# A change to a kernel

A Trainium2 kernel in raw Bass. Each change is traced through the code before it is run; then its result is given, and at the end why.

## The inputs

The reference program's inputs, by name, type and shape:

~~~text
x: float32 [16, 512, 128]
adj: float32 [512, 512]
L0_gnn_alpha_train: float32 [512]
L0_gnn_w: float32 [128, 128]
L0_gnn_d: float32 [128]
L0_gnn_fc_in_w: float32 [128, 128]
L0_gnn_fc_in_b: float32 [128]
L1_gnn_Wg0: float32 [128, 128]
L1_gnn_bg0: float32 [128]
L1_gnn_Wg1: float32 [128, 128]
L1_gnn_bg1: float32 [128]
L1_gnn_Wih: float32 [4, 512, 128]
L1_gnn_Whh: float32 [4, 512, 128]
L1_gnn_bih: float32 [4, 512]
L1_gnn_bhh: float32 [4, 512]
L2_gnn_W1: float32 [256, 128]
L2_gnn_b1: float32 [256]
L2_gnn_g1: float32 [256]
L2_gnn_be1: float32 [256]
L2_gnn_W2: float32 [128, 256]
L2_gnn_b2: float32 [128]
L2_gnn_g2: float32 [128]
L2_gnn_be2: float32 [128]
L3_gnn_W_lin: float32 [128, 128]
L3_gnn_W_val: float32 [128, 128]
L3_gnn_a: float32 [4, 32]
L3_gnn_W_out: float32 [128, 128]
L3_gnn_src: int32 [256]
L3_gnn_dst: int32 [256]
~~~

## The kernel

This version passes the check below. Parts that the changes do not touch are left out, as marked.

~~~python
import math
from contextlib import ExitStack
import concourse.bass as bass
from concourse import mybir
ALU = mybir.AluOpType
ACT = mybir.ActivationFunctionType
AX = mybir.AxisListType
F32 = mybir.dt.float32
F32R = mybir.dt.float32r
I32 = mybir.dt.int32
P = 128
EPS = 1e-5
# ... lines 13 to 17 left out
QB = 4
# ... lines 19 to 51 left out
def phase_operators(nc, sh, d):
    C, D, N = sh.C, sh.D, sh.N
    with ExitStack() as ctx:
# ... lines 55 to 79 left out
        NE = sh.NE
        K = NE // P
        R = sh.R
# ... lines 83 to 98 left out
        weightb = sb("weightb", [P, K, R])
        weights = sb("weights", [R, NE])
# ... lines 101 to 106 left out
        S = {n: sem(n) for n in names}
        a_in = [sem(f"a_in_{c}") for c in range(C)]
        order = ["wT", *(f"LT{j}" for j in range(C)), "R", "L2T0", "R2", "L2T1", "UA", "R34", "L2T2", "R58", "L2T3",
                 "PERM", "SMALL", "TA", "FR03", "FR47", "FR8", "UB", "L3T0", "TB", "V", "UC", "L3T1", "TC", "LG", "UD",
                 "L3T2", "L3T3", "BIAS"]
        at = {n: i for i, n in enumerate(order)}
        his = [n for n in order if n[:2] in ("LT", "L2", "L3") and n != "LG"]
# ... lines 114 to 127 left out
        def _(sp):
# ... lines 129 to 131 left out
            for k, name in enumerate(("src", "dst")):
# ... lines 133 to 135 left out
            for q in range(sh.NB // QB):
# ... lines 137 to 139 left out
                if q == 0:
                    for k, name in enumerate(("src", "dst")):
# ... lines 142 to 148 left out
        def _(pool):
# ... lines 150 to 162 left out
            for k, value in enumerate(sh.const_values):
# ... lines 164 to 171 left out
        def _(act):
# ... lines 173 to 192 left out
            act.activation(sh.lg[:, :], weights[:, :], ACT.Ln, bias=tiny[0:R, 0:1])
        @block.vector
        def _(dve):
# ... lines 196 to 202 left out
            def split(name):
# ... lines 204 to 248 left out
            for j in range(C):
                split(f"LT{j}")
            copy("R", RP[:, 1, :], bank("R")[:, 0:D])
# ... lines 252 to 256 left out
            split("L2T0")
# ... lines 258 to 269 left out
            split("L2T1")
# ... lines 271 to 278 left out
            split("L2T2")
# ... lines 280 to 290 left out
            split("L2T3")
            copy("PERM", ss[:, :, :], bank("PERM").rearrange("p (j e) -> p j e", j=2))
            copy("SMALL", sh.sc[:, :], bank("SMALL")[:, 0:K])
# ... lines 294 to 310 left out
            split("L3T0")
# ... lines 312 to 314 left out
            for k in range(K):
                ins = dve.tensor_scalar(weightb[:, k, :], ones[:, 0:R], weight[:, k:k + 1], None, ALU.mult)
# ... lines 317 to 320 left out
            split("L3T1")
            vectors_turned(2)
            copy("LG", weights[:, :], bank("LG")[0:R, 0:NE])
# ... lines 324 to 329 left out
            split("L3T2")
# ... lines 331 to 333 left out
            split("L3T3")
            copy("BIAS", sh.bias0[:, :, :], bank("BIAS").rearrange("p (c d) -> p c d", d=D))
        @block.tensor
        def _(pe):
            def begin(name, needs=()):
                upto = max([at[name] - 7] + [at[n] + 1 for n in needs])
                if upto > 0:
                    pe.wait_ge(S["dve_tile"], upto)
# ... lines 342 to 387 left out
            begin("R", ["wT"])
            done(pe.matmul(bank("R")[:, 0:D], wTd[:, :], wT[:, :], start=True, stop=True))
            l_power(2, 0)
            r_power("R2", 1, 1, "R")
# ... lines 392 to 421 left out
            for j in range(NCO):
                sizes.setdefault(rows_of(j)[0], []).append(j)
# ... lines 424 to 433 left out
            for k in range(K):
                ins = pe.matmul(bank("LG")[0:R, 0:NE], weightb[:, k, :], perm[:, k, :], start=(k == 0),
# ... lines 436 to 447 left out
class NormBuffers:
# ... lines 449 to 460 left out
    def apply_on_dve(self, dve, n, b, chunks=None, other=None):
        scale, shift = other or (self.scale, self.shift)
        C = self.sh.C
        for c in range(C) if chunks is None else chunks:
# ... lines 465 to 468 left out
def take_over(nc, sh, later):
    C, D, N, NB, J, NE = sh.C, sh.D, sh.N, sh.NB, sh.J, sh.NE
    bn = {}
    at = [-(-sh.region // 32) * 32]
    def room(name, shape, dt=F32, offset=None):
        t = nc.alloc_sbuf_tensor_at("z_" + name, shape, dt, offset=at[0] if offset is None else offset)
        if offset is None:
# ... lines 476 to 478 left out
    first = later - (NB - QB) * row
# ... lines 480 to 501 left out
    assert at[0] <= first
    sh.free_to = first
    sh.consts_at = first - 5120
    sh.hidden = room("hidden", [P, NB, J, N], offset=first)
# ... lines 506 to 511 left out
def phase_main(nc, sh, d):
    C, D, N, NB = sh.C, sh.D, sh.N, sh.NB
    NQ = NB // QB
    I, F, G, O = range(4)
    with ExitStack() as ctx:
# ... lines 517 to 551 left out
        J, K = sh.J, sh.NE // P
# ... lines 553 to 580 left out
        S = {n: sem("m_" + n) for n in names}
# ... lines 582 to 588 left out
        NS = len(steps)
        NF = sum(t > 0 for _, t, _ in steps)
        HS = sum(t < p_ - 1 for p_, t, _ in steps)
        def first_step(p_):
            return next(k for k in range(NS) if steps[k][0] == p_)
        def end_step(p_):
            return max(k for k in range(NS) if steps[k][0] == p_) + 1
# ... lines 596 to 606 left out
        HF = NS - HS
        def hf_before(k):
            return sum(t == p_ - 1 for p_, t, _ in steps[:k])
        def hs_before(k):
            return sum(t < p_ - 1 for p_, t, _ in steps[:k])
        set_tiles = [("A", j) for j in range(C)] + [("rs", 0), ("WI", 2), ("WI", 3), ("WH", 1), ("WH", 2), ("deg", 0), ("WI", 0),
                                                    ("WI", 1), ("WH", 0)]
        NSET = len(set_tiles)
        DEG = set_tiles.index(("deg", 0))
        FIRST_SUMS = set_tiles.index(("rs", 0))
        def turned_before(n):
            return sum(kind in ("A", "WI", "WH") for kind, _ in set_tiles[:n])
        def taps(q, b):
            return [("xt", q, b)] + [("y", q, b, r, c) for r in (1, 2) for c in range(C)]
        def back(q, b):
            return [("b", q, b, c) for c in range(C)] + [("xb", q, b)]
        def giant(kind, q, a):
            return [(kind, q, a, j) for j in (0, 1)] + ([("th", q, a)] if kind == "t" else [])
        def mix(q, b, layer):
            return [("c", q, b, layer, c) for c in range(C)]
        def weigh(q, b, layer):
            return [("v", q, b, layer)] + ([("relu", q, b)] if layer == 0 else [])
        def first_norm(q, a):
            return [("st1", q, a, 0), ("st1", q, a, 1), ("ln1", q, a)]
        def applied(q, b):
            return [("sh1", q, b // 2)] * (b % 2 == 0) + [("ap1", q, b)]
        def split(q, j):
            return [("xs", q, j)]
        def stages(q):
            return [taps(q, 0), split(q, 2), back(q, 0), taps(q, 1), split(q, 3), back(q, 1), giant("t", q, 0),
                    taps(q, 2), giant("s", q, 0), first_norm(q, 0), back(q, 2), applied(q, 0), taps(q, 3),
                    applied(q, 1), split(q, 4), back(q, 3), split(q, 5), giant("t", q, 1), mix(q, 0, 0), mix(q, 1, 0),
                    giant("s", q, 1), weigh(q, 0, 0), first_norm(q, 1), weigh(q, 1, 0), mix(q, 0, 1), applied(q, 2),
                    applied(q, 3), split(q, 6), mix(q, 1, 1), split(q, 7), weigh(q, 0, 1), weigh(q, 1, 1), mix(q, 2, 0),
                    split(q + 1, 0) if q < NQ - 1 else [], mix(q, 3, 0), split(q + 1, 1) if q < NQ - 1 else [],
                    weigh(q, 2, 0), weigh(q, 3, 0), mix(q, 2, 1), mix(q, 3, 1), weigh(q, 2, 1), weigh(q, 3, 1)]
        def norm2(q, b0, b1):
            return [("st2", q, b) for b in range(b0, b1)] + [("ln2", q, b0, b1)]
        def applied2(q, b0, b1):
            return [("sh2", q, b0, b1)] + [("ap2", q, b) for b in range(b0, b1)]
        def aggregated(n):
            return [("a", n, c) for c in range(C)]
        def widened(n):
            return [("w", n, j) for j in range(J)]
        def adjacency():
            return [[("xz", 0), ("dia",), ("at", 0)], [("at", 1), ("ah", 0)], [("ah", 1), ("al", 0), ("at", 2)],
                    [("al", 1), ("at", 3), ("ah", 2)], [("ah", 3), ("wt", 0), ("al", 2)], [("al", 3), ("wt", 1)],
                    [("xz", 1)]]
        def with_adjacency(parts):
            setup, merged = iter(adjacency()), []
            begin_ = parts.index(mix(NQ - 1, 2, 0))
            for n, part in enumerate(parts):
                merged.append(part)
                if n >= begin_ and part:
                    merged.append(next(setup, []))
            return merged + list(setup)
        HELD = 3
        def batch_norm():
            parts = [[("io",)]]
            for n in range(NB - QB - HELD):
                parts += [aggregated(n)] + [[("xz", n + 2)]] + ([widened(n - 1)] if n else [])
                parts += [[("gz", n)]] if n < C else [[("gs", n - C)]] if n < C + K else []
            return parts
        def flat(parts):
            return [item for part in parts for item in part]
        def prologue():
            sets = [("set", n) for n in range(NSET)]
            late = iter(sets[C + 1:])
            parts = [split(0, 0), split(0, 1), taps(0, 0)[:1], sets[0:C], taps(0, 0)[1:], split(0, 2), taps(0, 1),
                     split(0, 3), back(0, 0), [("own", 0)], taps(0, 2), [("own", 1)], back(0, 1), sets[C:C + 1],
                     [next(late)], [("own", 2)], giant("t", 0, 0), taps(0, 3), [("own", 3)],
                     giant("s", 0, 0), first_norm(0, 0), back(0, 2), applied(0, 0), [next(late)]]
            parts += [split(0, 4), applied(0, 1), split(0, 5), back(0, 3), [next(late)], giant("t", 0, 1)]
            rest = stages(0)
            rest = rest[rest.index(giant("t", 0, 1)) + 1:]
            for part in rest:
                parts.append(part)
                if part and part[0][0] in ("v", "s"):
                    parts.append([next(late, None)])
            parts.append(list(late))
            return [item for item in flat(parts) if item is not None] + [("H", 0, 0)]
        WORK = {"xt": 43, "y": 68, "b": 156, "t": 272, "s": 272, "c": 68, "r": 43, "at": 43, "wt": 43, "a": 68, "w": 68}
        def work_of(item):
# ... lines 690 to 695 stand in the diff
        order = prologue()
        for q_ in range(NQ):
# ... lines 698 to 717 stand in the diff
                first_, second_ = halves
                cut_ = next((i + 1 for i, item in enumerate(first_) if item[0] in EVACUATED or item[-1] == C - 1), 0)
                extra = {1: [("r", q_ - 1, 0)], 2: [("r", q_ - 1, 1)], 3: [("r", q_ - 1, 2), ("st2", q_ - 1, 0)],
                         4: [("r", q_ - 1, 3), ("st2", q_ - 1, 1)], 5: [("st2", q_ - 1, 2), ("st2", q_ - 1, 3)],
                         6: [("ln2", q_ - 1, 0, QB)], 7: [("sh2", q_ - 1, 0, QB), ("ap2", q_ - 1, 0)],
                         8: [("ap2", q_ - 1, 1)], 9: [("ap2", q_ - 1, 2)],
                         10: [("ap2", q_ - 1, 3)]}.get(k_, []) if q_ else []
                order += first_[:cut_] + before + first_[cut_:] + [("X", q_, k_)] + second_ + extra + [("L", q_, k_)]
        z_, q_ = NB - QB, NQ - 1
        order += [("r", q_, 0), ("r", q_, 1), ("C", q_, NS - 1)] + aggregated(z_ - 3) + [("xz", z_ - 1)]
        order += norm2(q_, 0, 2) + widened(z_ - 4) + aggregated(z_ - 2) + [("r", q_, 2), ("r", q_, 3)]
        order += applied2(q_, 0, 2) + [("xz", z_)] + widened(z_ - 3) + norm2(q_, 2, 4) + aggregated(z_ - 1)
        order += [("xz", z_ + 1)] + widened(z_ - 2) + widened(z_ - 1) + applied2(q_, 2, 4) + aggregated(z_)
        order += [("xz", z_ + 2)] + aggregated(z_ + 1) + [("xz", z_ + 3)] + widened(z_) + aggregated(z_ + 2)
        order += widened(z_ + 1) + aggregated(z_ + 3) + widened(z_ + 2) + widened(z_ + 3)
        ring, high = {}, {}
        for item_ in order:
            kind_ = item_[0]
            if kind_ in EVACUATED:
                name_ = item_
            elif kind_ == "a" and item_[2] == C - 1:
                name_ = item_[:2]
            elif kind_ in ("y", "c") and item_[4] == C - 1:
                name_ = item_[:4]
            else:
                continue
            ring[name_] = len(ring)
            if kind_ in ("xt", "y", "b", "a", "w") or name_ == ("wt", 0) or kind_ == "c" and item_[3] == 1:
                high[name_] = len(high)
        norms = [item_[1:] for item_ in order if item_[0] == "ln2"]
        mixes = [name for name in ring if name[0] == "c"]
        def mixed(q, b, layer):
            return mixes.index(("c", q, b, layer)) % BABY
        def bank(n):
            return sh.psum[:, 4 + n % 4, :]
        def y_of(q, b):
            return ypair[b % 2 if q == 0 else 0]
        def xs_reader(q, j):
            if j < 2:
                return ring["c", q - 1, QB - 2 + j, 0] if q else None
            return ring["y", q, j - 2, 2] if j < QB + 2 else ring["c", q, j - QB - 2, 0]
        def powers_used(eng):
            eng.wait_ge(S["ring_free"], ring["s", NQ - 1, QB // 2 - 1, 1] + 1)
        def set_target(kind, j, part):
            if kind == "A":
                return AT[part][:, j, :]
            return WI[:, j % 2, part, :, :] if kind == "WI" else WH[:, part, :, :]
        def bank_like(n, kind):
            o = sh.psum[:, n % 4, :]
            return o if kind == "A" else o.rearrange("p (g h) -> p g h", g=4)
        def by_pair(o):
            return o.rearrange("p (c b d) -> p c b d", c=2, b=2)
        def chunks(j):
            return slice(2 * j, 2 * j + 2)
        def pair_rows(q, a):
            n = QB * q + 2 * a
            return slice(n, n + 2)
        block = ctx.enter_context(nc.Block())
        @block.sync
        def _(sp):
            sp.dma_start(Wg0[:, :], d["L1_gnn_Wg0"]).then_inc(S["g_in"], 16)
            sp.dma_start(Wg1, d["L1_gnn_Wg1"]).then_inc(S["g_in"], 16)
            sp.dma_start(bg0, d["L1_gnn_bg0"].rearrange("(o h) -> o h", o=1).broadcast_to([P, D]))\
                .then_inc(S["g_in"], 16)
            sp.dma_start(bg1[:, :], d["L1_gnn_bg1"].rearrange("(h o) -> h o", o=1)).then_inc(S["g_in"], 16)
            sp.dma_start(wih[:, :, :].rearrange("p k (g h) -> p k g h", g=4),
                         d["L1_gnn_Wih"].rearrange("k (g p) h -> p k g h", p=P)).then_inc(S["w_in"], 16)
            sp.dma_start(whh[:, 0:MAX_SKIP - 1, :].rearrange("p k (g h) -> p k g h", g=4),
                         d["L1_gnn_Whh"][1:MAX_SKIP].rearrange("k (g p) h -> p k g h", p=P))\
                .then_inc(S["w_in"], 16)
            sp.dma_start(bi[:, :, :], d["L1_gnn_bih"].rearrange("k (g p) -> p k g", p=P)).then_inc(S["b_in"], 16)
            sp.dma_start(bh[:, :, :], d["L1_gnn_bhh"].rearrange("k (g p) -> p k g", p=P)).then_inc(S["b_in"], 16)
            def spilled(kind, j):
                return spill[j if kind == "WI" else MAX_SKIP + j]
            def slot(kind, j):
                if kind == "WI":
                    return WI[:, j % 2, :, :, :].rearrange("p a g h -> p (a g h)").bitcast(F32)
                return WH[:, :, :, :].rearrange("p a g h -> p (a g h)").bitcast(F32)
            for n, (kind, j) in enumerate(set_tiles):
                if kind == "deg":
# ... lines 798 to 809 left out
            def batch_norm_loads():
# ... lines 811 to 819 left out
                for k, name in enumerate(("W_lin", "W_val", "W_out")):
                    sp.dma_start(bn["aw"][:, k, :], d[f"L3_gnn_{name}"]).then_inc(S["aw_in"], 16)
                for k, name in enumerate(("b", "g", "be")):
# ... lines 823 to 828 left out
            for q in range(NQ):
                sp.wait_ge(gate_mm[O], NS * q + end_step(1))
                load("WI", 2)
                sp.wait_ge(gate_mm[O], NS * q + end_step(2))
                load("WI", 3)
                load("WH", 1)
                sp.wait_ge(gate_mm[O], NS * q + end_step(3))
# ... lines 836 to 840 left out
                if q < NQ - 1:
                    sp.wait_ge(gate_mm[O], NS * q + end_step(4))
# ... lines 843 to 845 left out
        def _(pe):
# ... lines 847 to 974 left out
            def from_input(q, k):
# ... lines 976 to 982 left out
                pe.wait_ge(S["xs_done"], NS * q + k + 1)
                for gate in gates_of(t):
                    per = NF if gate == F else NS
# ... lines 986 to 1001 left out
            for item in order:
# ... lines 1003 to 1032 left out
        def _(act):
# ... lines 1034 to 1043 left out
            def split_x(q, j):
                if xs_reader(q, j) is not None:
# ... lines 1046 to 1077 left out
            def split_h(q, k):
# ... lines 1079 to 1082 left out
                elif t == 0:
                    last = max(i for i in range(k) if steps[i][0] == p_ - 1
                               and (steps[i][2] == s if p_ > 2 else steps[i][2] // 2 == s))
                    act.wait_ge(S["h_done"], HF * q + hf_before(last) + 1)
                wait(act, gate_mm[O], NS * q + k - 1)
                act.activation(like(xh[:, s % 2, :], p_, n), hv, ACT.Copy).then_inc(S["x_hi"], 1)
            def lstm(q, k):
# ... lines 1090 to 1093 left out
                for gate in gates_of(t):
                    per = NF if gate == F else NS
# ... lines 1096 to 1099 left out
                    else:
                        wait(act, S["c_done"], NS * q + k)
# ... lines 1102 to 1104 left out
            def cell_tanh(q, k):
                p_, t, s = steps[k]
                n = view(p_, t, s, q)[1]
                act.wait_ge(S["c_done"], NS * q + k + 1)
# ... lines 1109 to 1139 left out
            for item in order:
# ... lines 1141 to 1178 left out
        def _(dve):
# ... lines 1180 to 1288 left out
            def apply_second(q, b):
                made = next(i for i, (q_, b0, b1) in enumerate(norms) if q_ == q and b0 <= b < b1)
# ... lines 1291 to 1336 left out
            def source_mask(k):
                if k == 0:
                    dve.wait_ge(S["iota_done"], 1)
                dve.tensor_scalar(sh.GsT[:, k, :], bn["iota"][:, :], sh.sc[:, k:k + 1], None, ALU.is_equal)
            def lstm(q, k):
# ... lines 1342 to 1344 left out
                def gate_is_there(gate):
                    per = NF if gate == F else NS
# ... lines 1347 to 1358 left out
            def hidden(q, k):
                p_, t, s = steps[k]
                hv, n = view(p_, t, s, q)
                dve.wait_ge(S["tanh_done"], NS * q + k + 1)
# ... lines 1363 to 1401 left out
            for item in order:
# ... lines 1403 to 1466 left out
        def _(pool):
# ... lines 1468 to 1500 left out
            def split_h(q, k):
                p_, t, s = steps[k]
                hv, n = view(p_, t, s, q)
                pool.wait_ge(S["x_hi"], NS * q + k + 1)
# ... lines 1505 to 1510 left out
            for item in order:
# ... lines 1512 to 1530 left out
def phase_batchnorm(nc, sh, d):
    C, D, N, NB = sh.C, sh.D, sh.N, sh.NB
    NP, NQ = NB // 2, NB // QB
    J = d["L2_gnn_W1"].shape[0] // P
    with ExitStack() as ctx:
# ... lines 1536 to 1541 left out
        R, NE, NH, DH = sh.R, sh.NE, *d["L3_gnn_a"].shape
        ss = sh.ss
        at = [sh.consts_at]
# ... lines 1545 to 1549 left out
        pf, pr = sh.pf, sh.pr = tuple(kept(name, [R, NE]) for name in ("pf", "pr"))
        same = sh.same = kept("same", [P, NE // P, NE])
        wide = sh.wide = kept("wide", [P, 2 * R - NH])
        bsc = sh.bsc = kept("bsc", [P, J + 1])
        bsh = sh.bsh = kept("bsh", [P, J + 1])
        ne = sb("ne", [R, NE])
# ... lines 1556 to 1560 left out
        S = {n: sem("b_" + n) for n in names}
# ... lines 1562 to 1567 left out
        def _(pe):
            def second(i, last):
# ... lines 1570 to 1579 left out
        def _(act):
            def second(i, last):
# ... lines 1582 to 1590 left out
        def _(dve):
# ... lines 1592 to 1606 left out
                    .then_inc(S["bn_done"], 1)
                dve.wait_ge(S["bn_done"], k + 1)
            def second_stats(n):
                dve.wait_ge(S["o_out"], n + 1)
                dve.bn_stats(st2[:, 0, bass.ds(n, 1), :], O2[:, bass.ds(n, 1), :]).then_inc(S["ost_done"], 1)
            def second(i, last):
                for b in range(QB):
                    n = QB * i + b
                    dve.wait_ge(S["o_mm"], n + 1)
                    dve.tensor_scalar(O2[:, bass.ds(n, 1), :], sh.psum[:, 4 + b, :], par2[:, 0, 0:1], None, ALU.add)\
                        .then_inc(S["o_out"], 1)
                    if not isinstance(i, int) or n >= 1:
                        second_stats(n - 1)
            def edge_constants():
                dve.wait_ge(S["wide0"], 1)
                dve.wait_ge(S["acol_in"], 16)
                for h in range(NH):
                    rows = slice(h * DH, (h + 1) * DH)
                    dve.tensor_copy(wide[rows, R - NH + h:R - NH + h + 1], acol[rows, 0:1])
                for k in range(NE // P):
                    dve.tensor_scalar(same[:, k, :], ss[:, 0, :], sh.sc[:, k:k + 1], None, ALU.is_equal)
                link(dve.tensor_tensor(ne[:, 1:NE], ss[0:R, 0, 1:NE], ss[0:R, 0, 0:NE - 1], ALU.not_equal))
                dve.tensor_scalar(pf[:, 1:NE], ne[:, 1:NE], LOWEST, None, ALU.mult)
                dve.tensor_scalar(pr[:, 0:NE - 1], ne[:, 1:NE], LOWEST, None, ALU.mult)
                dve.memset(pf[:, 0:1], LOWEST)
                dve.memset(pr[:, NE - 1:NE], LOWEST)
            batch_norm(list(range(J)), 0)
            edge_constants()
            peeled(dve, NQ, second)
            second_stats(NB - 1)
            dve.wait_ge(S["ost_done"], NB)
            batch_norm([J], 1)
        @block.gpsimd
        def _(pool):
            def batch_norm(cols, k):
                pool.wait_ge(S["bmv_done"], k + 1)
                n = cols.stop - cols.start
                pool.tensor_tensor(bsc[:, cols], bmv[:, cols, 1], sh.const[:, sh.EPS, 0:n], ALU.add).then_inc(S["bve"], 1)
                pool.wait_ge(S["bve"], k + 1)
                pool.tensor_tensor(bsc[:, cols], bsc[:, cols], sh.const[:, sh.ROOT, 0:n], ALU.pow).then_inc(S["brstd"], 1)
            pool.memset(wide[:, :], 0.0).then_inc(S["wide0"], 1)
            batch_norm(slice(0, J), 0)
            batch_norm(slice(J, J + 1), 1)
def phase_attention(nc, sh, d, out):
    C, D, N, NB = sh.C, sh.D, sh.N, sh.NB
    NE = sh.NE
    K = NE // P
    NH, DH = d["L3_gnn_a"].shape
    NQ = NB // QB
    R = sh.R
    AHEAD, BEHIND = 5, 9
    with ExitStack() as ctx:
        sb, sem = allocators(nc, ctx)
        GZ, GsT, WT, lg = sh.GZ, sh.GsT, sh.aWT, sh.lg
        pf, pr, same, wide = sh.pf, sh.pr, sh.same, sh.wide
        UV = sb("aUV", [P, NB, 2 * NE])
        V = UV[:, :, NE:2 * NE].rearrange("p n (k d) -> p n k d", k=K)
        XH = sb("aXH", [P, 2, N], F32R)
        XL = sb("aXL", [P, 2, N], F32R)
        assert nc.sbuf_base <= sh.consts_at
        sb("constants", [P, (sh.free_to - nc.sbuf_base) // 4])
        Z = sb("aZ", [P, QB, N])
        Y = sb("aY", [P, QB, N])
        lr = sb("lr", [P, QB, NE])
        sco = sb("sco", [R, NQ, NE])
        s1 = sb("s1", [R, NQ, NE])
        s2 = sb("s2", [R, NQ, NE])
        exT = sb("exT", [P, NQ, K * R])
        inverse = sb("inverse", [P, NQ, K * R])
        aT = sb("aT", [P, K, NB, NH])
        va = sb("va", [P, QB, K, D])
        vah = sb("vah", [P, QB, K, D], F32R)
        val = sb("val", [P, QB, K, D], F32R)
        norms = [(sb(f"n{k}work", [P, 3, NB * C]), sb(f"n{k}scale", [P, NB * C]), sb(f"n{k}shift", [P, NB * C]))
                 for k in (3, 4)]
        assert nc.sbuf_base <= sh.outputs_at
        O2, tmp = sh.outputs, sh.A
        norm = sh.norm
        names = ("z_done", "pe_dve", "dve_free", "pe_act", "act_free", "sc_mm", "own", "var3", "root3", "shift3",
                 "var4", "root4", "shift4", "x3_dve", "x3_act", "xh_done", "xl_done", "lr_done", "sc_done", "sd_done", "ex_done",
# ... lines 1687 to 1693 stand in the diff
                    ("sh3", 1), ("ap3", 1), ("xs", 1), ("p3", 2), ("T", 3), ("s3", 3)]
        def slot(k):
            t, m = k + AHEAD, k - BEHIND
            g, part = divmod(k - 6, QB)
            softmax = part if 0 <= g < NQ else None
            closing = False
            ready = [i for i, (b0, b1) in enumerate(GROUPS3) if b1 == t and k > 1] + [2] * (k == 0) + [3] * (k == 1)
            items = [("p3", i) for i in ready if i > 2]
            if 0 <= m + 1 < NB:
                items += [("vh", m + 1)]
            if k == 0:
                items += [("z", t)]
            if t + 1 < NB:
                items += [("z", t + 1)]
            if 0 <= k - 2 < NB:
                items += [("lr", k - 2)]
            if softmax == 0:
                items += [("sc", g), ("mx", g), ("df", g)]
            if 0 <= m - 2 < NB:
                items += [("R", m - 2)]
            if 0 <= m + 1 < NB:
                items += [("vl", m + 1)]
            if softmax == 0 and closing:
                items += [("ex", g)]
            if 0 <= m - 2 < NB:
                items += [("s4", m - 2)] + [("v4", i) for i, (b0, b1) in enumerate(GROUPS4) if b1 == m - 1]
            if k < NB:
                items += [("G", k)]
            if k == 0:
                items += [("T", t - 1)]
            if t < NB:
                items += [("T", t)]
            if 4 <= k + 2 < NB:
                items += [("xs", k + 2)]
            if softmax == 0 and not closing:
                items += [("ex", g)]
            if 0 <= k - 1 < NB:
                items += [("U", k - 1)]
            if softmax == 1 and not closing:
                items += [("at", g), ("ec", g)]
            items += [("sh3", i) for i in ready]
            items += [("ap3", n) for n in ((2,), (3, 4))[k] if n < NB] if k < 2 else [("ap3", k + 3)] * (k + 3 < NB)
            if k < 2:
                items += [("xs", k + 2)]
            if k == 0:
                items += [("s3", t - 1), ("v3", 3)]
            if t < NB:
                items += [("s3", t)] + [("v3", i) for i, (b0, b1) in enumerate(GROUPS3) if b1 == t + 1]
            if 0 <= m < NB:
                items += [("S", m)]
            if 0 <= k - 2 < NB:
                items += [("W", k - 2)]
            if softmax == 1 and not closing:
                items += [("dn", g)]
            if 0 <= m - 1 < NB:
                items += [("P", m - 1)]
            if softmax == 0 and closing:
                items += [("at", g), ("ec", g), ("dn", g)]
            if 0 <= m + 2 < NB:
                items += [("va", m + 2)]
            items += [("p4", i) for i, (b0, b1) in enumerate(GROUPS4) if b1 == m - 1]
            for i, (b0, b1) in enumerate(GROUPS4):
                if b1 == m - 2:
                    items += [("sh4", i)]
# ... lines 1758 to 1776 stand in the diff
                dve_ring[item_] = len(dve_ring)
            elif item_[0] in ("G", "U", "S"):
                act_ring[item_] = len(act_ring)
        DVE_BANKS, ACT_BANKS = (0, 1, 6), (2, 3, 4, 5)
        def dve_bank(item):
            return sh.psum[:, DVE_BANKS[dve_ring[item] % len(DVE_BANKS)], :]
        def act_bank(item):
            return sh.psum[:, ACT_BANKS[act_ring[item] % len(ACT_BANKS)], :]
        def xb(n):
            return sh.X[:, :, n, :]
        def by_chunk(ap):
            return ap.rearrange("p (c d) -> p c d", c=C)
        def group_of(groups, n):
            return next(g for g, (b0, b1) in enumerate(groups) if b0 <= n < b1)
        def weighted_low(eng, n):
            eng.wait_ge(S["va_hi"], n + 1)
            if n and low_on_dve(n) != low_on_dve(n - 1):
                eng.wait_ge(S["va_lo"], n)
            low_part(eng, val[:, n % QB, :, :], va[:, n % QB, :, :], vah[:, n % QB, :, :])\
                .then_inc(S["va_lo"], 1)
        block = ctx.enter_context(nc.Block())
        @block.sync
        def _(sp):
            ov = out.rearrange("b (c p) d -> p c b d", p=P)
            done = halved = 0
            for item in order:
                if item[0] == "ap4":
                    n = item[1]
                    done, halved = done + 1, halved + (len(chunks4(n)[0]) > 0)
                    if chunks4(n)[0]:
                        sp.wait_ge(S["x4_dve"], halved)
                    sp.wait_ge(S["x4_act"], done)
                    sp.dma_start(ov[:, :, n, :], sh.X[:, :, n, :]).then_inc(S["stored"], 16)
            sp.wait_ge(S["stored"], 16 * NB)
        @block.tensor
        def _(pe):
            def begin_dve(item):
                n = dve_ring[item]
                wait(pe, S["dve_free"], n - len(DVE_BANKS) + 1)
            def begin_act(item):
                n = act_ring[item]
                wait(pe, S["act_free"], n - len(ACT_BANKS) + 1)
            def turned(n):
                pe.wait_ge(S["z_done"], n + 1)
                begin_dve(("T", n))
                for c in range(C):
                    cols = slice(c * P, (c + 1) * P)
                    ins = pe.transpose(dve_bank(("T", n))[:, cols], tmp[:, n % QB, cols], sh.ident[:, :])
                ins.then_inc(S["pe_dve"], 1)
            def gather(n):
                pe.wait_ge(S["xl_done"], n + 1)
                begin_act(("G", n))
                for c in range(C):
                    cols = slice(c * D, (c + 1) * D)
                    for part in (XH, XL):
                        ins = pe.matmul(act_bank(("G", n)), part[:, n % 2, cols], GZ[:, c, :, :],
                                        start=(c == 0 and part is XH), stop=(c == C - 1 and part is XL))
                ins.then_inc(S["pe_act"], 1)
            def project_edges(n):
                pe.wait_ge(S["act_free"], act_ring["G", n] + 1)
                begin_act(("U", n))
                to = act_bank(("U", n))
                pe.matmul(to[:, 0:NE], WT[:, 0, :], Z[:, n % QB, 0:NE], start=True, stop=True)
                for k in range(K):
                    cols = slice(NE + k * P, NE + (k + 1) * P)
                    ins = pe.matmul(to[:, cols], Z[:, n % QB, cols], WT[:, 1, :], start=True, stop=True)
                ins.then_inc(S["pe_act"], 1)
            def scores(n):
                b = n % QB
                if b == 0:
                    wait(pe, S["sc_done"], n // QB)
                pe.wait_ge(S["lr_done"], n + 1)
                pe.matmul(sh.psum[0:R, 7, 0:NE], wide[:, R - NH - NH * b:2 * R - NH - NH * b], lr[:, b, :],
                          start=(b == 0), stop=(b == QB - 1)).then_inc(S["sc_mm"], 1)
            def attention_turned(g):
                to = dve_bank(("at", g))
                pe.wait_ge(S["ex_done"], g + 1)
                begin_dve(("at", g))
                for k in range(K):
                    ins = pe.transpose(to[:, k * R:(k + 1) * R], s2[:, g, k * P:(k + 1) * P], sh.ident[0:R, 0:R])
                ins.then_inc(S["pe_dve"], 1)
            def denominators(g):
                to = dve_bank(("dn", g))
                pe.wait_ge(S["dve_free"], dve_ring["at", g] + 1)
                begin_dve(("dn", g))
                for k in range(K):
                    for j in range(K):
                        ins = pe.matmul(to[:, k * R:(k + 1) * R], same[:, j, k * P:(k + 1) * P],
                                        exT[:, g, j * R:(j + 1) * R], start=(j == 0), stop=(j == K - 1))
                ins.then_inc(S["pe_dve"], 1)
            def scatter(n):
                pe.wait_ge(S["va_lo"], n + 1)
                begin_act(("S", n))
                for k in range(K):
                    for part in (vah, val):
                        ins = pe.matmul(act_bank(("S", n)), part[:, n % QB, k, :], GsT[:, k, :],
                                        start=(k == 0 and part is vah), stop=(k == K - 1 and part is val))
# ... lines 1874 to 1881 left out
            for kind, n in order:
# ... lines 1883 to 1892 left out
                elif kind == "dn":
# ... lines 1894 to 1899 left out
        def _(act):
# ... lines 1901 to 1916 left out
            def weighted_high(n):
# ... lines 1918 to 1920 left out
                act.activation(vah[:, n % QB, :, :], va[:, n % QB, :, :], ACT.Copy).then_inc(S["va_hi"], 1)
            def apply(n, k, chunks):
                act.wait_ge(S[f"shift{k}"], group_of((GROUPS3, GROUPS4)[k - 3], n) + 1)
# ... lines 1924 to 1928 left out
            for item in order:
# ... lines 1930 to 1940 left out
                elif kind == "ex":
                    exponentials(n)
                elif kind == "vh":
# ... lines 1944 to 1946 left out
                elif kind == "ap4":
                    apply(n, 4, chunks4(n)[1]).then_inc(S["x4_act"], 1)
        @block.vector
        def _(dve):
# ... lines 1951 to 1991 left out
            def exponentials_copied(g):
                dve.wait_ge(S["pe_dve"], dve_ring["at", g] + 1)
                dve.tensor_copy(exT[:, g, :], dve_bank(("at", g))[:, 0:K * R]).then_inc(S["dve_free"], 1)
            def attention(g):
                dve.wait_ge(S["pe_dve"], dve_ring["dn", g] + 1)
                link(dve.reciprocal(inverse[:, g, :], dve_bank(("dn", g))[:, 0:K * R]))
# ... lines 1998 to 2007 left out
            for item in order:
# ... lines 2009 to 2011 left out
                elif kind == "R":
# ... lines 2013 to 2026 left out
                elif kind == "sc":
                    dve.wait_ge(S["sc_mm"], QB * n + QB)
                    dve.tensor_tensor(sco[:, n, :], sh.psum[0:R, 7, 0:NE], lg[:, :], ALU.add).then_inc(S["sc_done"], 1)
                elif kind == "mx":
                    maximum(n)
                elif kind == "df":
                    dve.tensor_tensor(s1[:, n, :], sco[:, n, :], s2[:, n, :], ALU.subtract).then_inc(S["sd_done"], 1)
                elif kind == "ec":
                    exponentials_copied(n)
                elif kind == "dn":
                    attention(n)
                elif kind == "vl" and low_on_dve(n):
                    weighted_low(dve, n)
                elif kind == "s4":
                    ins = row_stats(("P", n))
                    if any(n + 1 == b1 for _, b1 in GROUPS4):
                        link(ins)
                elif kind == "v4":
                    variances(rows_of(GROUPS4, n), norms[1][0]).then_inc(S["var4"], 1)
                elif kind == "sh4":
                    shifts(4, n, rows_of(GROUPS4, n))
                elif kind == "ap4" and chunks4(n)[0]:
                    dve.wait_ge(S["shift4"], group_of(GROUPS4, n) + 1)
                    apply(n, 4, chunks4(n)[0]).then_inc(S["x4_dve"], 1)
        @block.gpsimd
        def _(pool):
# ... lines 2053 to 2058 left out
            def weighted(n):
                pool.wait_ge(S["dve_free"], dve_ring["dn", n // QB] + 1)
                if n >= QB:
                    pool.wait_ge(S["va_lo"], n - QB + 1)
                for k in range(K):
                    ins = pool.tensor_tensor(va[:, n % QB, k, :].rearrange("p (h e) -> p h e", h=NH),
# ... lines 2065 to 2067 left out
            for kind, n in order:
# ... lines 2069 to 2073 left out
                elif kind == "va":
                    weighted(n)
                elif kind == "vl" and not low_on_dve(n):
                    weighted_low(pool, n)
                elif kind == "p4":
                    roots(4, GROUPS4, n)
def diffusion_gnn_stack(nc, out, **d):
    sh = Shared()
    sh.NB, sh.N, sh.D = d["x"].shape
    sh.C = sh.N // P
    assert sh.D == P and sh.NB % QB == 0 and sh.N == 512
    with ExitStack() as ctx:
# ... lines 2086 to 2097 left out
        sh.R = QB * d["L3_gnn_a"].shape[0]
# ... lines 2099 to 2103 left out
        sh.sc = sb("sc", [P, sh.NE // P])
        sh.lg = sb("lg", [sh.R, sh.NE])
# ... lines 2106 to 2136 left out
~~~

## The check

Each version is built for the chip and then run in the instruction-level simulator with its race detector on. The run must end, and the outputs must be finite and agree with the reference within bounds. A version can fail by a data race, a semaphore race, a deadlock, NaN or inf, wrong values, a read of memory that it has not written, or a refusal by the build. The simulator fills memory that was never written with NaN and refuses most reads of bytes that still belong to an earlier tile.

## Change 1, to the kernel above

~~~diff
--- before.py
+++ after.py
@@ -690,6 +690,21 @@
             if item[0] == "v":
                 return 88 if item[3] == 0 else 68
             return WORK.get(item[0], 0)
+        def follows(a, b):
+            if a is None:
+                return False
+            pair_ = a[0], b[0]
+            return pair_ in (("y", "b"), ("b", "t"), ("t", "s"), ("c", "v")) or pair_ == ("v", "c") and b[3] == 1
+        def cuts(filling):
+            places, spent, last, after = [(0, 0, 0)], 0, None, 0
+            for n, item in enumerate(filling):
+                if work_of(item):
+                    if last:
+                        places.append((after, spent, 0 if follows(last, item) else NEAR))
+                    last, after = item, n + 1
+                    spent += work_of(item)
+            return places + [(len(filling), spent, 0)]
+        NEAR = 150
         FILL = {(1, True): 450, (2, True): 700, (2, False): 360, (3, True): 660, (3, False): 430, (4, True): 520,
                 (4, False): 350}
         EVACUATED = ("xt", "b", "t", "s", "v", "r", "at", "wt", "w")
@@ -698,20 +713,19 @@
             filling = flat(stages(q_ + 1)) if q_ < NQ - 1 else flat(batch_norm())
             if q_ == NQ - 2:
                 filling = flat(with_adjacency(stages(q_ + 1)))
-            at_, spent, goal = 0, 0, 0
+            places = cuts(filling)
+            at_, goal = 0, 0
             scale_ = sum(map(work_of, filling)) / sum(FILL[p_, t_ == 0] for p_, t_, _ in steps)
             for k_ in range(NS):
                 p_, t_, _ = steps[k_]
                 halves = []
                 for part_ in (0.5, 1.0) if t_ else (1.0, 1.0):
                     upto = goal + FILL[p_, t_ == 0] * scale_ * part_
-                    now = []
-                    while at_ < len(filling) and (spent + work_of(filling[at_]) / 2 <= upto or work_of(filling[at_]) == 0
-                                                  or k_ == NS - 1 and part_ == 1.0):
-                        spent += work_of(filling[at_])
-                        now.append(filling[at_])
-                        at_ += 1
-                    halves.append(now)
+                    to_ = min((place for place in places if place[0] >= at_), key=lambda place: abs(place[1] - upto) + place[2])[0]
+                    if k_ == NS - 1 and part_ == 1.0:
+                        to_ = len(filling)
+                    halves.append(filling[at_:to_])
+                    at_ = to_
                 goal += FILL[p_, t_ == 0] * scale_
                 before = [("C", q_, k_ - 1)] if k_ else [("C", q_ - 1, NS - 1)] if q_ else []
                 before += [("H", q_, k_ + 1)] if k_ < NS - 1 else [("H", q_ + 1, 0)] if q_ < NQ - 1 else []
@@ -1687,7 +1701,7 @@
                  "soft", "va_done", "va_hi", "va_lo", "x4_dve", "x4_act", "stored")
         S = {n: sem("a_" + n) for n in names}
         GROUPS3 = [(0, 1), (1, 2), (2, 3)] + [(b, min(b + 2, NB)) for b in range(3, NB, 2)]
-        GROUPS4 = [(0, 4), (4, 8), (8, 12), (12, 14), (14, 15), (15, 16)]
+        GROUPS4 = [(0, 4), (4, 7), (7, 9), (9, 11), (11, 13), (13, 15), (15, 16)]
         def first_part():
             return [("z", 0), ("z", 1), ("T", 0), ("z", 2), ("s3", 0), ("v3", 0), ("p3", 0), ("T", 1), ("z", 3), ("s3", 1),
                     ("v3", 1), ("p3", 1), ("T", 2), ("z", 4), ("sh3", 0), ("ap3", 0), ("xs", 0), ("s3", 2), ("v3", 2),
@@ -1758,19 +1772,31 @@
                 if b0 <= m - 2 - (b1 - b0) < b1:
                     items += [("ap4", m - 2 - (b1 - b0))]
             return items
+        def drain():
+            first = [("vh", 10), ("sc", 3), ("mx", 3), ("df", 3), ("S", 9), ("vl", 10), ("S", 10), ("ex", 3), ("va", 11), ("ap4", 3),
+                     ("R", 7), ("at", 3), ("vh", 11), ("ec", 3), ("vl", 11), ("sh4", 1), ("dn", 3), ("va", 12)]
+            weighted = [("P", 8), ("ap4", 4), ("P", 9), ("s4", 7), ("R", 8), ("vh", 12), ("S", 11), ("R", 9), ("vl", 12),
+                        ("va", 13), ("s4", 8), ("v4", 2), ("P", 10), ("p4", 2), ("S", 12), ("vh", 13), ("s4", 9), ("R", 10),
+                        ("vl", 13), ("va", 14), ("ap4", 5), ("P", 11), ("S", 13), ("vh", 14), ("s4", 10), ("R", 11),
+                        ("vl", 14), ("va", 15), ("v4", 3), ("p4", 3), ("P", 12), ("sh4", 2), ("ap4", 6), ("S", 14),
+                        ("vh", 15), ("s4", 11), ("R", 12), ("vl", 15)]
+            last = [("P", 13), ("ap4", 7), ("S", 15), ("s4", 12), ("v4", 4), ("p4", 4), ("R", 13), ("sh4", 3), ("ap4", 8),
+                    ("P", 14), ("s4", 13), ("ap4", 9), ("R", 14), ("P", 15), ("s4", 14), ("v4", 5), ("p4", 5), ("sh4", 4),
+                    ("R", 15), ("ap4", 10), ("s4", 15), ("v4", 6), ("p4", 6), ("ap4", 11), ("ap4", 12), ("sh4", 5),
+                    ("ap4", 13), ("ap4", 14), ("sh4", 6), ("ap4", 15)]
+            return first + weighted + last
         order = first_part()
-        for k_ in range(NB + BEHIND + 5):
+        for k_ in range(NB + 2):
             order += slot(k_)
-        for g_, (b0_, b1_) in enumerate(GROUPS4):
-            order += [item for item in [("sh4", g_)] + [("ap4", b) for b in range(b0_, b1_)] if item not in order]
+        order += drain()
         def chunks3(n):
             split = C // 2 if n < 3 else C - 1 if 5 < n < 11 else 1
             return range(0, split), range(split, C)
         def chunks4(n):
-            split = C // 2 if n >= NB // 2 else 0
+            split = 0 if n < QB else 1 if n < NB - 2 else C // 2
             return range(0, split), range(split, C)
         def low_on_dve(n):
-            return n >= NB - BEHIND + 1
+            return n >= NB - QB
         dve_ring, act_ring = {}, {}
         for item_ in order:
             if item_[0] in ("T", "at", "dn", "P"):
~~~

### Trace

1. Hunks in diff order.
   - `follows`, `cuts`, `NEAR = 150`: Python helpers that list cut places in `filling`.
   - Filling loop: the `now` walk becomes a nearest-place choice, `filling[at_:to_]`. It moves LSTM items ("C", "H", "X", "L") relative to the filling; ring banks 4..7 and S["ring_free"] follow `order`.
   - `GROUPS4`: six groups become seven (var4, root4, shift4 and the norm-4 rows).
   - `drain()`: replaces slots k = NB+2 .. NB+BEHIND+4 and the final "sh4"/"ap4" loop.
   - `chunks4`: DVE/Activation division of the last apply (x4_dve, x4_act).
   - `low_on_dve`: threshold 8 becomes 12 (va_lo, `val`).

2. Helpers. `NEAR` is assigned after `cuts` is defined, but the call comes later, in the `q_` loop, so the name exists. `places` starts at (0,0,0) and ends at `(len(filling), spent, 0)`. `at_` is always a place index, so `min` never sees an empty sequence. Closes.

3. Is any filling item lost or repeated? First trip: `at_` = 0, `halves.append(filling[0:to_])`, `at_ = to_`. For t = 0 both parts use factor 1.0, so `upto` is equal, the same place is again nearest, and the second half is empty. A middle trip starts where the last stopped. At `k_ == NS - 1` with part 1.0, `to_ = len(filling)`. Every item is emitted once, in its old relative order.

4. Can a moved cut put a filling item ahead of an LSTM item it needs? Zero-work items such as "xz", "ln1" and "ap1" formerly joined the current part and now fall after the cut, hence later. Work items move to the nearest place, biased by at most 150 units against splitting a non-dependent pair. "a" for n = 8 in the last group needs "ap2" of group NQ-2, in `extra` at k_ = 7; it lies near the end of its filling. `ring`, `high`, `norms` and `mixes` are recomputed from the finished `order`, so the counts printed from them, such as `xs_reader`, follow the move. The waits of the individual items and the list `steps` are left out; the printed lines show no inversion.

5. Coverage of slots and drain, NB = 16, BEHIND = 9. The last slot is k = 17, m = 8. It emits vh 9, lr 15, R 6, vl 9, s4 6, v4 1 (b1 = 7 = m-1), W 15, S 8, P 7, va 10, p4 1. Softmax group 3 would start at k = 18. Drain holds sc/mx/df/ex/at/ec/dn 3, vh 10..15, vl 10..15, S 9..15, va 11..15, P 8..15, R 7..15, s4 7..15: each continues exactly. U 15 fell at k = 16. For "ap4" the slot test on group 0 gives m-6 = 0, 1, 2 at k = 15, 16, 17; group 1 would need m = 9. Drain begins at ap4 3 and runs to 15. Nothing is missing or doubled.

6. Group statistics. v4 0, p4 0 occur at k = 14 and sh4 0 at k = 15; sh4 1 is in drain before ap4 4. v4 2 follows s4 8, v4 3 follows s4 10, v4 4 follows s4 12, v4 5 follows s4 14, v4 6 follows s4 15. Each p4 follows its v4 and each sh4 its p4. ap4 7 follows sh4 2, ap4 9 follows sh4 3, ap4 11 follows sh4 4, ap4 13 follows sh4 5, ap4 15 follows sh4 6. The increments stay in index order, as `group_of(GROUPS4, n) + 1` needs.

7. DVE ring, three banks (0, 1, 6). Let P 7 be index i: at 3 = i+1, dn 3 = i+2, P 8 = i+3, P 9 = i+4. P 8 waits for i+1 frees, given by R 7 if "R" evacuates the bank; R 7 precedes. P 9 waits for the `ec` copy, P 10 for the at/dn work, P 11 for R 8, P 15 for R 12: all earlier in the list. No cycle.

8. Does dve_free still count in ring order? If "s4" freed the bank, s4 7 now comes after ec 3 and dn 3, and the count would name the wrong item. The printed "s4" branch takes `ins = row_stats(("P", n))` and only sometimes links it, which suits "R" as the evacuator; then frees run R 7, ec 3, dn 3, R 8, R 9, in ring order. Lines 1951-1991 and 2013-2026 are left out, so this remains the main unseen point.

9. R n then s4 n on DVE: the Trainium skill's VectorE page says a same-engine read-after-write is not safe by itself. In the earlier slots for small n the pair was already adjacent ("vl" was on pool), so the new spacing is never closer; the wait itself is in a left-out line.

10. Weighted values, slots n % 4. `weighted` waits va_lo >= n-3: va 11 waits 8, va 12 waits 9, va 15 waits 12. vl 8..11 are now on pool; each precedes the va needing it. DVE starts at n = 12, where `low_on_dve(n) != low_on_dve(n - 1)` gives `wait_ge(S["va_lo"], 12)`: all pool increments are complete before DVE adds one. PE waits n+1, and with this order each count is met by one definite set of increments. GpSimd touches only SBUF here, so the operand is legal.

11. Do `vah`, `val` and `Y` reuse slots too early? vh 12 follows S 8 and va 12; S 12 follows vl 12; S 15 follows vl 15. The Y slot of S 13 is that of P 9, listed before; S 14 after P 10, S 15 after P 11. The wait inside vh (lines 1918-1920) is left out, but its producer comes earlier, so no cycle results.

12. Act ring, four banks: after U 15, S 7, S 8 come S 9, S 10 and the rest, with only "S" items, evacuated in list order. Act runs ex 3 after S 10; ex 3 needs df 3 on DVE, which waits only on 16 scores, all from W up to 15. PE's `at 3` follows S 10, whose vl 10 is on pool. No engine waits on a later item.

13. `chunks4`: n < 4 gives an empty DVE range, 4..13 one chunk, 14 and 15 two. Sync counts `halved` with the same `len(chunks4(n)[0]) > 0` and DVE increments x4_dve under the same test; ap4 is ascending. Act always has chunks, so x4_act counts each n. First: n = 0, done 1, halved 0; n = 4, done 5, halved 1; n = 15, done 16, halved 12. Exact, and the chunks stay disjoint.

14. Weighing. No buffer grows and no operand changes kind. The riskiest access is the `val` hand-over from pool to DVE at n = 12, closed by `eng.wait_ge(S["va_lo"], n)`. Residual doubts are the unseen evacuation of P (step 8) and the moved LSTM cuts (step 4). The printed lines support a forecast of passing.

Verdict before the run: it passes the check (chance of passing: 77 in 100).

### Result

The version passed the check.

## Why change 1 passed

A near version deadlocked:

~~~text
DeadlockException: Deadlock detected!
simulate(): machine quiescent with 5 timeline(s) still parked — deadlock:
  The program has branches, so an instruction said to be still to come may never run.
  Core 0: SP is stuck at I-12486 (UnconditionalBranch, just after kernel.py:1835): a_stored (Sem239) is 240 and must be >= 256. Everything found on this core that adds to it has run; SP I-10806 (DMACopy, kernel.py:1835) is the last in program order.
  Core 0: PE is stuck at I-12494 (EventSemaphore, just after kernel.py:1906): barrier_Pool_Activation_PE_DVE_SP_release (Sem97) is 0 and must be >= 1. PL I-12501 (EventSemaphore) would add 4, but comes 1 instruction after I-12500, where PL is stuck.
[cut]
~~~

From that version to this one:

~~~diff
--- before.py
+++ after.py
@@ -1774,5 +1774,5 @@
             return items
         def drain():
-            first = [("vh", 10), ("sc", 3), ("mx", 3), ("df", 3), ("S", 9), ("vl", 10), ("S", 10), ("ex", 3), ("va", 11),
+            first = [("vh", 10), ("sc", 3), ("mx", 3), ("df", 3), ("S", 9), ("vl", 10), ("S", 10), ("ex", 3), ("va", 11), ("ap4", 3),
                      ("R", 7), ("at", 3), ("vh", 11), ("ec", 3), ("vl", 11), ("sh4", 1), ("dn", 3), ("va", 12)]
             weighted = [("P", 8), ("ap4", 4), ("P", 9), ("s4", 7), ("R", 8), ("vh", 12), ("S", 11), ("R", 9), ("vl", 12),
~~~

The delicate place is the hand-over from the shortened slot loop to the hand-written drain. `for k_ in range(NB + 2)` ends at k = 17, where m = 8. For group (0, 4) the test `b0 <= m - 2 - (b1 - b0) < b1` yields `("ap4", m - 6)`, so ap4 0, 1 and 2 come at k = 15, 16 and 17. Item 3 would need a slot with m = 9. The deleted loop `item not in order` used to append any "sh4" or "ap4" item that was missing; nothing does so now. `("ap4", 3)` in `first` supplies it, and the drain lists 4 to 15.

The near version differs only in lacking that entry. SP issues one store per "ap4" item, each adding 16 to S["stored"], yet ends with `sp.wait_ge(S["stored"], 16 * NB)`, that is 256. Fifteen stores give 15 × 16 = 240. The message states this: a_stored is 240 and must be >= 256, and everything found that adds to it has run. PE, by its printed line, is parked on the block's release barrier, likely as a consequence of SP not arriving.

The deciding rule comes from the code: a final wait on a constant count needs every item exactly once. With all 16 in `order`, 256 is reached.

The trace in hindsight. Step 5 decided it: it recounted the last slot at k = 17, found "ap4" at 0, 1, 2, and saw "Drain begins at ap4 3", the very item whose absence hung the near version. It did not tie this to the 256 on S["stored"], and the closing step named the `val` hand-over as the riskiest access instead; that hand-over is indeed closed by `eng.wait_ge(S["va_lo"], n)`.

Steps 4, 8, 9, 11 and 12 rest partly on left-out lines: item waits, who evacuates P, the read-after-write wait, Y reuse, and act-ring evacuation. The pass settles these for this simulated run; on the chip they are not run.

To carry over. When a generated schedule tail with a catch-all loop is replaced by a hand-written list, count each item kind across the last generated slot and the list, and compare it with the constant in the final wait.
